# A change to a kernel

A Trainium2 kernel in raw Bass. Each change is traced through the code before it is run; then its result is given, and at the end why.

## The inputs

The reference program's inputs, by name, type and shape:

~~~text
L0_attn_x: float32 [4, 512, 256]
L0_attn_wq: float32 [256, 256]
L0_attn_wk: float32 [64, 256]
L0_attn_wv: float32 [64, 256]
L0_attn_wo: float32 [256, 256]
L0_ffn_SU_ug: float32 [256]
L0_ffn_SU_dp: float32 [1024]
L0_ffn_Wscale_ug: float32 [2048]
L0_ffn_Wscale_dp: float32 [256]
L0_ffn_W_up: float32 [1024, 256]
L0_ffn_W_gate: float32 [1024, 256]
L0_ffn_W_down: float32 [256, 1024]
L1_attn_weight_qkv: float32 [768, 256]
L1_attn_weight_out: float32 [256, 256]
L1_ffn_gate_weight: float32 [64, 256]
L1_ffn_e_score_correction_bias: float32 [64]
L1_ffn_gate_proj: float32 [64, 176, 256]
L1_ffn_up_proj: float32 [64, 176, 256]
L1_ffn_down_proj: float32 [64, 256, 176]
~~~

## The kernel

This version passes the check below. Parts that the changes do not touch are left out, as marked.

~~~python
import numpy as np
from contextlib import ExitStack
import concourse.bass as bass
from concourse import mybir
F32 = mybir.dt.float32
BF16 = mybir.dt.bfloat16
FP16 = mybir.dt.float16
U32 = mybir.dt.uint32
I32 = mybir.dt.int32
ALU = mybir.AluOpType
ACT = mybir.ActivationFunctionType
AX = mybir.AxisListType
P = 128
B, T, D = 4, 512, 256
TOK = B * T
NT = TOK // P
TPB = T // P
KD = D // P
# ... lines 19 to 28 left out
VW = 32
# ... lines 30 to 32 left out
SCALE1 = DH1 ** -0.5
NE, TOPK, NG, TOPG = 64, 8, 8, 4
EPG = NE // NG
INTER1 = 176
# ... lines 37 to 43 stand in the diff
NLOAD = NBLK
# ... lines 45 to 57 stand in the diff
def psum(ctx, nc, name, shape, dt=F32):
    return ctx.enter_context(nc.psum_tensor(name, shape, dt))
def sems(ctx, nc, *names):
    return [ctx.enter_context(nc.semaphore(n)) for n in names]
def prime(eng, *semaphores):
    for s in semaphores:
        eng.sem_inc(s, 1)
def apart(eng, sem):
    eng.sem_inc(sem, 1)
class Chain:
    def __init__(self, eng, sem):
        self.eng, self.sem, self.base, self.n = eng, sem, 0, 0
    def did(self, ins):
        ins.then_inc(self.sem, 1)
        self.n += 1
    def last(self):
        self.eng.wait_ge(self.sem, self.base + self.n)
    def step(self, ins):
        self.did(ins)
        self.last()
# ... lines 78 to 83 left out
class Late:
    COUNT = 10
    def __init__(self, ctx, nc):
        self.w_o = sbuf(ctx, nc, "l_w_o", [P, KD, D])
        self.w_r = sbuf(ctx, nc, "l_w_r", [P, KD, NE])
        self.w_qkv = sbuf(ctx, nc, "l_w_qkv", [P, KD, 3 * D])
        self.w_o1 = sbuf(ctx, nc, "l_w_o1", [P, KD, D])
        self.sums = sbuf(ctx, nc, "l_sums", [P, 3, P], BF16)
# ... lines 92 to 98 stand in the diff
            eng.dma_start(w[:, :, :], t[name].rearrange("(k p) i -> p k i", p=P)).then_inc(landed, 16)
        eng.dma_start(self.sums[:, :, :], t["sums"]).then_inc(landed, 16)
        eng.dma_start(self.bias[:, :], t["router_bias"].partition_broadcast(P)).then_inc(landed, 16)
        eng.dma_start(self.tok_id[:, :], t["tok_id"]).then_inc(landed, 16)
        eng.dma_start(self.iota[:, :], t["iota"].partition_broadcast(P)).then_inc(landed, 16)
        eng.dma_start(self.ids[:, :], t["ids"]).then_inc(landed, 16)
        eng.dma_start(self.iota_f[:, :], t["iota_f"].partition_broadcast(P)).then_inc(landed, 16)
class Ring:
    NS, NW, SOON, FIRST = 8, 16, 2, 8
    def __init__(self, ctx, nc, yn):
        self.w_gu = sbuf(ctx, nc, "e_w_gu", [P, self.NW, KD, 2 * INTER1])
        self.w_d = sbuf(ctx, nc, "e_w_d", [P, self.NW, 2, D])
        spare_gu = self.w_gu[:, self.FIRST:self.NW].rearrange("p s k i -> p (s k i)")
        spare_d = self.w_d[:, self.FIRST:self.NW].rearrange("p s k d -> p (s k d)")
        self.early_xT = spare_gu[:, 0:NT * KD * P].rearrange("p (n c) -> p n c", n=NT)
        self.early_logits = spare_gu[:, NT * KD * P:NT * (KD * P + NE)].rearrange("p (n e) -> p n e", n=NT)
        self.early = [spare_d[:, i * NT * NE:(i + 1) * NT * NE] for i in range(4)]
        self.x = yn[:, :, :].rearrange("p n d -> p (n d)")[:, 0:self.NS * ROW].rearrange("p (s c) -> p s c", c=ROW)
        self.x_in = sems(ctx, nc, *(f"e_x_in{i}" for i in range(self.NS)))
        self.w_in = sems(ctx, nc, *(f"e_w_in{i}" for i in range(self.FIRST)))
    def load(self, eng, t, e):
        s = e % self.NW
        eng.dma_start(self.w_gu[:, s].rearrange("p k i -> p (k i)"),
                      t["e_gu"][e].rearrange("p k i -> p (k i)")).then_inc(self.w_in[e % self.FIRST], 16)
        eng.dma_start(self.w_d[0:HI1, s].rearrange("p k d -> p (k d)"),
                      t["e_down"][e].rearrange("p k d -> p (k d)")).then_inc(self.w_in[e % self.FIRST], 16)
    def gather(self, eng, t, inv, j):
        eng.indirect_dma_start(self.x[:, j % self.NS, :], None, t["rows"],
                               bass.IndirectOffsetOnAxis(inv[:, j:j + 1], 0)).then_inc(self.x_in[j % self.NS], 16)
def layer0(nc, t, x_sb, yn, ident, late):
    ctx = ExitStack()
    with ctx:
# ... lines 131 to 141 left out
        mask = sbuf(ctx, nc, "a_mask", [P, T])
# ... lines 143 to 177 left out
        spare = probs[:, :, :].rearrange("p g c -> p (g c)")
# ... lines 179 to 192 left out
        ps_h = (ps_f[:, :], ps_t[:, :, :].rearrange("p a c -> p (a c)"))
        (id_in, const_in, mask_in, ones_in, late_in, had_in, wgu_in, wd_in, wqkv_in, scale_in, dve_step, pool_step,
         had_ready, had_copied, down_had, down_copied, w_ready, v_clear, var_ready, std_ready, rstd_ready,
# ... lines 196 to 209 stand in the diff
        k_loaded = sems(ctx, nc, "a_k_loaded0", "a_k_loaded1")
        block = ctx.enter_context(nc.Block())
        UNITS = [[(0, 0)], [(3, 0), (1, P)], [(2, 0)]]
# ... lines 213 to 215 left out
        def ffn_at(s):
            n, c = divmod(s - FFN0, 16)
            return (n, c) if 0 <= n < 2 * B and c < 12 else (None, None)
# ... lines 219 to 229 left out
        def load_k(eng, b):
            if b >= 2:
                eng.wait_ge(st_ready, (b - 1) * 32 * 3)
# ... lines 233 to 239 left out
        def _(sp):
# ... lines 241 to 252 left out
            sp.dma_start(mask[:, :], t["mask"]).then_inc(mask_in, 16)
            for r in range(2):
                sp.dma_start(kT[MROW:RQ, r], t["ones"].to_broadcast([NP_, HKV, T])).then_inc(ones_in, 16)
# ... lines 256 to 282 left out
            for n in range(STEPS + 1):
# ... lines 284 to 288 left out
                if m % TPB == 0 and m < STEPS:
                    for r in range(2):
                        sp.wait_ge(stored[r], (m + TPB) // 2 * 16)
# ... lines 292 to 306 stand in the diff
        def rotated(f):
            return (rot_dve if f in ON_DVE else rot_pool, turn(f) * STEPS_R + 3)
        def rotate(eng, E, f, did, done):
            rot_, rot_b_, rest_ = (rot, rot_b, rest) if f in ON_DVE else (p_rot, p_rot_b, p_rest)
            ch = Chain(eng, did)
            ch.base = turn(f) * STEPS_R
            eng.wait_ge(qkv_copied, (f + 1) * 2)
# ... lines 314 to 316 left out
            cos = rope[:, f % TPB, 0:1, :].to_broadcast([P, QK // HD, HD])
# ... lines 318 to 324 left out
            if f >= 2:
                eng.wait_ge(partsT_ready, f - 1)
# ... lines 327 to 331 left out
            E.tensor_tensor(heads[:, :, 2, :], rest3, heads[:, :, 1, :], ALU.subtract).then_inc(done, 1)
            eng.wait_ge(done, turn(f) + 1)
        def normalize_x(E, f, done):
            E.tensor_scalar(yn[:, f, :], x_sb[:, f, :], mv[:, f, 0:1], rstd[:, f:f + 1],
                            ALU.subtract, ALU.mult).then_inc(done, 1)
        @block.gpsimd
        def _(pool):
            pool.memset(parts[:, :, NP_ * QK:], 0.0).then_inc(pad_set, 1)
# ... lines 340 to 342 left out
            def split(n):
                pool.wait_ge(neg_ready, n + 1)
                if n >= 2:
                    pool.wait_ge(m_in, (n - 1) * NP_ * 16)
                mp = m_parts[:, n % 2]
                nc.gpsimd.tensor_copy(mp[:, 0, :], negmaxT[:, :]).then_inc(m_split, 1)
                pool.wait_ge(m_split, n * NP_ + 1)
                nc.gpsimd.tensor_tensor(m_rest[:, :], negmaxT[:, :], mp[:, 0, :], ALU.subtract)\
                  .then_inc(m_rested, 1)
                pool.wait_ge(m_rested, n + 1)
                nc.gpsimd.tensor_copy(mp[:, 1, :], m_rest[:, :]).then_inc(m_split, 1)
                pool.wait_ge(m_split, n * NP_ + 2)
                nc.gpsimd.tensor_tensor(mp[:, 2, :], m_rest[:, :], mp[:, 1, :], ALU.subtract)\
                  .then_inc(m_split, 1)
# ... lines 357 to 372 left out
        def _(act):
            act.dma_start(x_sb[:, 0:TPB, :], t["x"][0:T, :].rearrange("(i p) d -> p i d", p=P)).then_inc(x_in[0], 16)
            act.dma_start(ident[:, :], t["ident"]).then_inc(id_in, 16)
# ... lines 376 to 381 left out
            act.wait_ge(warm_set, 1)
            nc.scalar.activation(warm[:, :], warm[:, :], ACT.Sqrt).then_inc(warm_set, 1)
# ... lines 384 to 451 left out
            act.wait_ge(half_ready, 1)
            for s in range(END):
# ... lines 454 to 457 left out
                if y is not None:
                    act.wait_ge(pv_done, y + 1)
                    if y:
                        act.wait_ge(yT_ready, y)
                    nc.scalar.activation(y_raw[:, :], ps_y[:, :], ACT.Copy).then_inc(y_copied, 1)
# ... lines 463 to 484 left out
        def _(dve):
# ... lines 486 to 503 left out
            V.memset(warm[:, :], 1.0).then_inc(warm_set, 1)
# ... lines 505 to 517 left out
            V.tensor_scalar(half_g[:, :], ws_ug[:, 1, :], 0.5, None, ALU.mult).then_inc(half_ready, 1)
            dve.wait_ge(half_ready, 1)
            V.tensor_tensor(half_gu[:, :], half_g[:, :], ws_ug[:, 0, :], ALU.mult).then_inc(half_ready, 1)
            dve.wait_ge(half_ready, 2)
            dve.wait_ge(mask_in, 16)
            def down_piece(n):
                if n == 0:
                    dve.wait_ge(down_copied, 4)
                if n < 6:
                    h, src, dst = 1 << n // 2, (wd_a, wd_raw, wd_a)[n // 2], (wd_raw, wd_a, wd_raw)[n // 2]
# ... lines 528 to 536 left out
                else:
                    s = slice((n - 8) * 4, (n - 7) * 4)
                    V.tensor_tensor(w_down[:, s, :], wd_raw[:, s, :],
                                    ws_dp.rearrange("p (a d) -> p a d", a=1).to_broadcast([P, 4, D]),
                                    ALU.mult).then_inc(w_ready, 1)
# ... lines 542 to 552 left out
            def normalize(y):
                dve.wait_ge(yT_ready, y + 1)
                y4 = ps_t[:, :, :].rearrange("p a (j c) -> p a j c", c=VW)
                V.reciprocal(rden[:, :, :], y4[:, :, :, HD]).then_inc(den_ready, 1)
                dve.wait_ge(den_ready, y + 1)
# ... lines 558 to 560 left out
                V.tensor_tensor(o[:, :, G, :, h, :], y4[:, :, :, 0:HD],
                                rden[:, :, :].rearrange("p a (j c) -> p a j c", c=1)
                                .to_broadcast([P, TPB, 4, HD]), ALU.mult).then_inc(norm_done, 1)
            def gate(n, i):
                dve.wait_ge(th_ready, n * NI0 + i + 1)
                V.scalar_tensor_tensor(th[:, i % 2, :], th[:, i % 2, :], 1.0, ps_f[:, 0:HALF],
                                       ALU.add, ALU.mult).then_inc(g_ready, 1)
# ... lines 568 to 570 left out
                V.scalar_tensor_tensor(hT[:, i, :], ps_f[:, HALF:2 * HALF], half_gu[:, i:i + 1],
                                       th[:, i % 2, :], ALU.mult, ALU.mult).then_inc(h_ready, 1)
            def add(n, i):
                f = n * 2 + i
                dve.wait_ge(down_ready, f + 1)
                V.tensor_tensor(x_sb[:, f, :], x_sb[:, f, :], ps_f[:, 0:D], ALU.add).then_inc(added, 1)
# ... lines 577 to 601 left out
        def _(pe):
# ... lines 603 to 631 left out
            def parts_T(f):
                pe.wait_ge(parts_dve if f in ON_DVE else parts_pool, turn(f) + 1)
# ... lines 634 to 641 left out
            pe.wait_ge(pad_set, 1)
# ... lines 643 to 677 left out
            def max_scores(i, u):
# ... lines 679 to 689 left out
                for a, c in MUNITS[u]:
                    ins = nc.tensor.matmul(ps_s[:, x % 2, c:c + (a + 1) * P],
                                           qT[0:MROW, n % NQ, g, a * P:(a + 1) * P],
                                           kT[0:MROW, b % 2, g, 0:(a + 1) * P], start=True, stop=True,
                                           skip_group_check=True)
                ins.then_inc(max_ready, 1)
            def key_scores(i, u):
# ... lines 697 to 705 left out
                for a, c in UNITS[u]:
                    nc.tensor.matmul(ps_e[:, x % 2, c:c + T - a * P], kT[:, b % 2, g, a * P:(a + 1) * P],
                                     qT[:, n % NQ, g, a * P:T], start=True, stop=False,
                                     skip_group_check=True)
# ... lines 710 to 712 left out
            def values(y, u):
                n, G = divmod(y, 2)
                b = n // REP
                if u == 0:
                    if y:
                        pe.wait_ge(y_copied, y)
# ... lines 719 to 728 left out
            def transpose_y(y):
                pe.wait_ge(y_copied, y + 1)
                if y:
                    pe.wait_ge(norm_done, y)
# ... lines 733 to 736 left out
                ins.then_inc(yT_ready, 1)
            def transpose_max(n):
# ... lines 739 to 742 left out
                if y > 0:
                    pe.wait_ge(norm_done, min(y, 2 * STEPS))
                if n:
                    pe.wait_ge(neg_ready, n)
                nc.tensor.transpose(ps_t[0:HKV * TPB, 0, :],
                                    headmax[:, n % 2].rearrange("p g a -> p (g a)"),
                                    ident[:, :]).then_inc(mT_ready, 1)
# ... lines 750 to 812 left out
def layer1_front(nc, t, x_sb, yn, ident, late, xT, logits, qkv1):
    ctx = ExitStack()
    with ctx:
# ... lines 816 to 829 left out
        (step, yT_ready, yT_copied, o_ready, x_added, var_ready, std_ready, rstd_ready, xn_dve, xn_pool,
         xn_stored, xT_ready, xT_copied, r_ready, r_copied) = sems(
# ... lines 832 to 839 left out
        def normalize(E, n, done):
            E.tensor_scalar(xn[:, n, :], x_sb[:, n, :], mv[:, n, 0:1], rstd[:, n:n + 1],
                            ALU.subtract, ALU.mult).then_inc(done, 1)
# ... lines 843 to 855 left out
        def _(act):
            def copy_yT(n):
                act.wait_ge(yT_ready, n + 1)
# ... lines 859 to 865 left out
            def copy_xT(n):
                act.wait_ge(xT_ready, n + 1)
                nc.scalar.activation(xT[:, n, :], ps_xT[:, n % 2, 0:D], ACT.Copy).then_inc(xT_copied, 1)
            def copy_r(n):
                act.wait_ge(r_ready, n + 1)
                nc.scalar.activation(logits[:, n, :], ps_r[:, n % 2, 0:NE], ACT.Copy).then_inc(r_copied, 1)
# ... lines 872 to 887 left out
        def _(dve):
# ... lines 889 to 896 left out
            for n in range(NT):
                b, a = divmod(n, TPB)
                dve.wait_ge(o_ready, n + 1)
                V.tensor_tensor(x_sb[:, n, :], x_sb[:, n, :], ps_o[:, n % 2, 0:D], ALU.add).then_inc(x_added, 1)
# ... lines 901 to 915 left out
        def _(pe):
            def transpose_y(n):
# ... lines 918 to 922 left out
                ins.then_inc(yT_ready, 1)
# ... lines 924 to 939 left out
            def router(n):
# ... lines 941 to 943 left out
                for k in range(KD):
                    ins = nc.tensor.matmul(ps_r[:, n % 2, 0:NE], xT[:, n, k * P:(k + 1) * P], w_r[:, k, :],
# ... lines 946 to 948 left out
            for n in range(NT + AHEAD):
# ... lines 950 to 952 left out
                    output(n)
                if n >= AHEAD:
                    transpose_x(n - AHEAD)
# ... lines 956 to 968 stand in the diff
        w, picked = (x.rearrange("p (n e) -> p n e", e=NE) for x in ring.early[0:2])
        ta, tb = ring.early[2:4]
# ... lines 971 to 977 stand in the diff
        hi = sbuf(ctx, nc, "d_hi", [P, NT * NG, 4])
        lo = sbuf(ctx, nc, "d_lo", [P, NT * NG, 4])
        hi2 = sbuf(ctx, nc, "d_hi2", [P, NT * NG, 2])
# ... lines 981 to 990 left out
        slot_i = sbuf(ctx, nc, "d_slot_i", [P, NT * 8], I32)
        pos_i = sbuf(ctx, nc, "d_pos_i", [P, 2, NT * 8], I32)
        be = sbuf(ctx, nc, "d_be", [P, 4])
        be_i = sbuf(ctx, nc, "d_be_i", [P, 4], I32)
        done = sbuf(ctx, nc, "d_done", [1, NE])
        oh_1, oh_p = (x.bitcast(FP16).rearrange("p (i k c) -> p i k c", i=2, k=EIGHT) for x in (ta, tb))
        oh_b2 = sbuf(ctx, nc, "d_oh_b", [P, NOH - 1, EIGHT, NLOAD], FP16)
        oh_b = [oh_b2[:, 0], oh_b2[:, 1],
# ... lines 999 to 1004 stand in the diff
        (inv_ready, step, sig_done, sel_ready, tot_ready, cum_ready, sum_ready, pos_ready, oh_equal, oh_ready, oh_scaled, oh_used, be_ready, be_moved,
         w_ready, w_out, zeroed, cleared, qkv_ready, qkv_copied) = sems(
            ctx, nc, *("d_" + s for s in (
                "inv_ready step sig_done sel_ready tot_ready cum_ready sum_ready pos_ready oh_equal oh_ready oh_scaled oh_used be_ready be_moved "
# ... lines 1009 to 1015 stand in the diff
            sp.dma_start(t["rows"][TOK:TOK + P, :], zeros[:, :]).then_inc(cleared, 16)
            sp.wait_ge(w_ready, NT)
            sp.dma_start(t["rows"][0:TOK, D:ROW].rearrange("(n p) e -> p n e", p=P), w[:, :, :])\
              .then_inc(w_out, 16)
            for e in range(ring.FIRST):
                ring.load(sp, t, e)
            sp.wait_ge(be_ready, 1)
            for r in range(2):
                sp.dma_start(t["segments"].rearrange("(a p r) -> r p a", p=P, r=2)[r], be_i[:, 2 * r:2 * r + 2],
                             allow_slow_non_contiguous=True).then_inc(be_moved, 16)
            sp.dma_start(t["segments_f"].rearrange("(c p) -> p c", p=P), be[:, :],
                         allow_slow_non_contiguous=True).then_inc(be_moved, 16)
            sp.wait_ge(be_moved, 48)
            sp.dma_start(seg_expert[:, :], t["segments"].rearrange("(a c) -> a c", a=1))\
              .then_inc(be_moved, 16)
            for r in range(2):
                sp.dma_start(expert_f[r * SEG:(r + 1) * SEG, :],
                             t["segments_f"][r * 2 * P:(r + 1) * 2 * P].partition_broadcast(SEG)).then_inc(be_moved, 16)
            sp.wait_ge(be_moved, 96)
# ... lines 1035 to 1040 stand in the diff
            for j in range(ring.SOON):
                ring.gather(pool, t, inv, j)
        @block.scalar
        def _(act):
            nc.scalar.activation(sc[:, :, :], logits[:, :, :], ACT.Sigmoid).then_inc(sig_done, 1)
# ... lines 1046 to 1050 left out
            def scale(i):
                act.wait_ge(oh_equal, i + 1)
                if i >= 2:
                    act.wait_ge(oh_used, (i - 1) * EIGHT)
# ... lines 1055 to 1079 left out
        def _(dve):
# ... lines 1081 to 1136 left out
            V.tensor_scalar(wsum[:, :], wsum[:, :], RSCALE, None, ALU.mult).then_inc(sum_ready, 1)
# ... lines 1138 to 1145 left out
            ch.step(V.tensor_scalar(done[:, :], done[:, :], 2.0 ** 23, None, ALU.add))
            ch.step(V.tensor_scalar(last[:, :], done[:, :], -2.0 ** 23, None, ALU.add))
            dve.wait_ge(cum_ready, 1)
            tt(val[:, :, :], ps_cum[:, :, :].rearrange("p a (n e) -> p (a n) e", e=NE),
               base.rearrange("p (a e) -> p a e", a=1).to_broadcast([P, NT, NE]), ALU.add)
            for i in range(NT):
                ch.did(V.max(v8[:, i, :], val[:, i, :]))
            ch.last()
            ch.step(V.tensor_scalar(slot_i[:, :], v8[:, :, :].rearrange("p n k -> p (n k)"),
                                    -1.0 - CHOSEN, None, ALU.add))
            ch.did(V.tensor_scalar(pos_i[:, 0, :], slot_i[:, :], P - 1, None, ALU.bitwise_and))
# ... lines 1157 to 1162 stand in the diff
                V.tensor_tensor(out.rearrange("p k (c r) -> p k c r", r=2),
                                iota[:, 0:n].rearrange("p (a c r) -> p a c r", a=1, r=2).to_broadcast(shape),
                                pos2[:, a, i * EIGHT:(i + 1) * EIGHT, :].rearrange("p k (a r) -> p k a r", a=1)
                                .to_broadcast(shape), ALU.is_equal).then_inc(done, 1)
            for i in range(NT):
                if i >= 2:
                    dve.wait_ge(oh_scaled, i - 1)
                equal(oh_1[:, i % 2], 0, i, P, oh_equal)
# ... lines 1171 to 1191 stand in the diff
                if n >= 2 and c == 0 and k == 0:
                    pe.wait_ge(qkv_copied, n - 1)
                ins = nc.tensor.matmul(ps_qkv[:, n % 2, c, 0:384], xT[:, n, k * P:(k + 1) * P],
# ... lines 1195 to 1210 left out
            for a in range(2):
                nc.tensor.matmul(ps_cum[:, a, :], sums[:, 0, :],
                                 selb[:, a * half:(a + 1) * half, :].rearrange("p n e -> p (n e)"),
                                 start=True, stop=False, skip_group_check=True)
                last = (a + 1) * half - 1
                for i in range(last):
                    first = max(a * half, i + 1)
                    n = last + 1 - first
                    nc.tensor.matmul(ps_cum[:, a, (first - a * half) * NE:512].rearrange(
                                         "p (n e) -> p n e", e=NE),
                                     sums[:, 1, :], selb[:, i:i + 1, :].to_broadcast([P, n, NE]),
                                     start=False, stop=False, skip_group_check=True)
                ins = nc.tensor.matmul(ps_cum[:, a, :], sums[:, 2, :],
                                       selb[:, a * half:(a + 1) * half, :].rearrange("p n e -> p (n e)"),
                                       start=False, stop=True, skip_group_check=True)
# ... lines 1226 to 1247 stand in the diff
        xT = sbuf(ctx, nc, "e_xT", [P, 2, 2, KD * P])
        pick = sbuf(ctx, nc, "e_pick", [P, NE])
        weight = sbuf(ctx, nc, "e_weight", [P, NQ])
# ... lines 1251 to 1253 left out
        y = sbuf(ctx, nc, "e_y", [P, NY, D])
        s_gu = sbuf(ctx, nc, "e_s_gu", [P, 2, KD, 2 * INTER1])
        s_d = sbuf(ctx, nc, "e_s_d", [HI1, 2, 2, D])
        prod = sbuf(ctx, nc, "e_prod", [P, B, D])
# ... lines 1258 to 1263 stand in the diff
        ps_gu = psum(ctx, nc, "e_ps_gu", [P, 2, 512])
        ps_hT = psum(ctx, nc, "e_ps_hT", [P, 512])
        ps_y = psum(ctx, nc, "e_ps_y", [P, 2, 512])
        ps_yT = psum(ctx, nc, "e_ps_yT", [P, 512])
        ps_o = psum(ctx, nc, "e_ps_o", [P, 512])
        (w_ready, xT_ready, xT_copied, weighed, gu_ready, silu_ready, h_ready, hT_ready,
         hT_copied, y_ready, y_copied, waits, step, w_copied, s_ready, e_ready, y1_ready, yT_ready,
         yT_copied, o_ready) = sems(
            ctx, nc, *("e_" + s for s in (
                "w_ready xT_ready xT_copied weighed gu_ready silu_ready h_ready hT_ready "
                "hT_copied y_ready y_copied waits step w_copied s_ready e_ready y1_ready yT_ready "
                "yT_copied o_ready").split()))
        y_out = sems(ctx, nc, *(f"e_y_out{i}" for i in range(NY)))
# ... lines 1277 to 1296 stand in the diff
            return 4 * (j // 2) + j % 2 + (5 if j + 2 < NBLK else 3)
        def part(j):
            n, x = divmod(j, BPN)
            if x < 3 * B:
                return n, x // 3, (0, 1, 3)[x % 3]
            x -= 3 * B + 1
            if x < 0:
                return n, B - 1, 5
# ... lines 1305 to 1327 stand in the diff
                pool.wait_ge(xT_ready, j - NS + 1)
                pool.wait_ge(weighed, j - NS + 1)
                apart(pool, waits)
                ring.gather(pool, t, inv, j)
            for j in range(ring.SOON, NS):
# ... lines 1333 to 1342 stand in the diff
                if i + NS + LEAD < NBLK:
                    pool.wait_ge(gu_ready, i + 1)
                    refill(i + NS + LEAD)
                if i >= BEHIND:
                    store(i - BEHIND)
        @block.scalar
        def _(act):
            def silu(j):
# ... lines 1351 to 1353 left out
                nc.scalar.activation(sg[:, j % 2, :], ps_gu[:, j % 2, 0:INTER1], ACT.Silu)\
                  .then_inc(silu_ready, 1)
            def copy_y(j):
                act.wait_ge(y_ready, j + 1)
                act.wait_ge(weighed, j + 1)
                if j >= NY:
                    act.wait_ge(y_out[j % NY], j // NY * 16)
                nc.scalar.activation(y[:, j % NY, :], ps_y[:, j % 2, 0:D], ACT.Copy,
                                     scale=weight[:, j % NQ:j % NQ + 1]).then_inc(y_copied, 1)
# ... lines 1363 to 1376 left out
            for m in range(PAIRED + 1):
                two = (2 * m, 2 * m + 1)
                if m < PAIRED:
                    for j in two:
# ... lines 1381 to 1384 left out
                        if k == 5:
                            act.wait_ge(s_ready, n * B + B)
# ... lines 1387 to 1396 left out
            for i in range(NT):
                act.wait_ge(yT_ready, i + 1)
# ... lines 1399 to 1402 left out
            for i in range(NT):
                act.wait_ge(*done_of(i))
                act.dma_start(t["out"][i * P:(i + 1) * P, :], x_sb[:, i, :]).then_inc(stored, 16)
            act.wait_ge(stored, NT * 16)
        @block.vector
        def _(dve):
            V = nc.vector
            ch = Chain(dve, step)
            def copy_x(m):
                dve.wait_ge(xT_ready, 2 * m + 2)
                V.tensor_copy(xT[:, m % 2].rearrange("p a c -> p (a c)"), ps_xT[:, :]).then_inc(xT_copied, 1)
            def weigh(j):
                if j >= NQ:
                    dve.wait_ge(y_copied, j - NQ + 1)
# ... lines 1417 to 1421 left out
            def gate(j):
# ... lines 1423 to 1425 left out
                V.tensor_tensor(h[:, j % 2, :], sg[:, j % 2, :], ps_gu[:, j % 2, INTER1:2 * INTER1],
                                ALU.mult).then_inc(h_ready, 1)
# ... lines 1428 to 1432 left out
            def attention(n, l, k):
# ... lines 1434 to 1465 left out
                if k == 8:
                    V.tensor_reduce(qkv1[:, l * TPB + n, 0:D], prod[:, 0:m, :].rearrange("p m d -> p d m"),
                                    AX.X, ALU.add).then_inc(y1_ready, 1)
            def add_attention(q):
                i = ON_DVE[q]
                dve.wait_ge(o_ready, q + 1)
                V.tensor_tensor(x_sb[:, i, :], x_sb[:, i, :], ps_out[q % 2][:, 0:D], ALU.add).then_inc(o_added, 1)
# ... lines 1473 to 1476 left out
            for m in range(PAIRED):
# ... lines 1478 to 1482 left out
                if m + 2 < PAIRED:
                    copy_x(m + 2)
                copy_h(m)
# ... lines 1486 to 1492 stand in the diff
                    ch.step(V.tensor_scalar(turns[:, :], turns[:, :], 2.0 ** 23, None, ALU.add))
# ... lines 1494 to 1511 stand in the diff
                pe.wait_ge(x_in[j % NS], (j // NS + 1) * 16)
                if j >= 2 and j % 2 == 0:
                    pe.wait_ge(xT_copied, j // 2)
                for k in range(KD):
                    c = j % 2 * KD * P + k * P
                    ins = nc.tensor.transpose(ps_xT[:, c:c + P],
                                              x[:, j % NS, k * P:(k + 1) * P], ident[:, :])
                ins.then_inc(xT_ready, 1)
            def expert_of(j):
                return pe.value_load(seg_expert[0:1, 2 * j:2 * j + 1], min_val=0, max_val=NE - 1)
# ... lines 1522 to 1542 left out
            def down(j, expert):
# ... lines 1544 to 1546 left out
                if j >= 2:
                    pe.wait_ge(y_copied, j - 1)
# ... lines 1549 to 1559 left out
            for m in range(PAIRED + 1):
# ... lines 1561 to 1571 left out
                    for j in two:
                        transpose_x(j + 4)
                if m < PAIRED:
# ... lines 1575 to 1581 stand in the diff
                for k in range(KD):
                    ins = nc.tensor.transpose(ps_turned[q % 2][:, k * P:(k + 1) * P],
                                              qkv1[:, order[q], k * P:(k + 1) * P], ident[:, :])
                ins.then_inc(yT_ready, 1)
# ... lines 1586 to 1591 left out
            pe.wait_ge(y1_ready, NT)
            turn_y(0)
            for q in range(len(ON_DVE)):
                turn_y(q + 1)
# ... lines 1596 to 1612 stand in the diff
    with ctx:
        x_sb = sbuf(ctx, nc, "x_sb", [P, NT, D])
        yn = sbuf(ctx, nc, "yn", [P, NT, D])
        ident = sbuf(ctx, nc, "ident_sb", [P, P])
        late = Late(ctx, nc)
        layer0(nc, t, x_sb, yn, ident, late)
        ring = Ring(ctx, nc, yn)
        qkv1 = sbuf(ctx, nc, "qkv1", [P, NT, 3 * D])
        inv = sbuf(ctx, nc, "inv", [P, NLOAD], U32)
        dst = sbuf(ctx, nc, "dst", [P, NLOAD], U32)
# ... lines 1623 to 1631 stand in the diff
    while h.shape[0] < P:
        h = np.block([[h, h], [h, -h]])
    c["had"] = np.stack([h / 16, -h / 16, h / 32], axis=1).astype(np.float32)
    c["ident"] = np.eye(P, dtype=np.float32)
    causal = np.where(np.arange(P)[None, :] > np.arange(P)[:, None], -3e38, 0.0)
    c["mask"] = np.concatenate([np.zeros((P, T - P)), causal], axis=1).astype(np.float32)
    c["causal"] = causal.T.astype(np.dtype("bfloat16"))
    before = np.arange(P)[:, None] < np.arange(P)[None, :]
    c["sums"] = np.stack([before, np.ones((P, P)), CHOSEN * np.eye(P)], axis=1).astype(np.dtype("bfloat16"))
    n = np.arange(NT)[None, :]
    c["tok_id"] = ((1 + (np.arange(P)[:, None] + P * (n % (NT // 2))) / 1024.0)
                   * 2.0 ** (n // (NT // 2) - 7)).astype(np.float32)
# ... lines 1644 to 1650 stand in the diff
    theta = (1.0 / 10000.0 ** (np.arange(0, HD, 2, dtype=np.float32) / HD)).astype(np.float32)
    freqs = np.arange(T, dtype=np.float32)[:, None] * theta[None, :]
    cos = np.repeat(np.cos(freqs), 2, axis=1)
    sin = np.stack([-np.sin(freqs), np.sin(freqs)], axis=-1).reshape(T, HD)
    c["rope"] = np.stack([cos, sin], axis=1).astype(np.float32).reshape(TPB, P, 2, HD)\
# ... lines 1656 to 1690 left out
~~~

## The check

Each version is built for the chip and then run in the instruction-level simulator with its race detector on. The run must end, and the outputs must be finite and agree with the reference within bounds. A version can fail by a data race, a semaphore race, a deadlock, NaN or inf, wrong values, a read of memory that it has not written, or a refusal by the build. The simulator fills memory that was never written with NaN and refuses most reads of bytes that still belong to an earlier tile.

## Change 1, to the kernel above

~~~diff
--- before.py
+++ after.py
@@ -37,7 +37,6 @@
 HI1 = INTER1 // 2
 RSCALE = 2.5
 SEG = P // 2
-PARTS = 4
 NBLK = (TOK * TOPK + NE * SEG) // P
 BPN = 40
 assert NBLK == TPB * BPN
@@ -45,13 +44,16 @@
 ROW = D + NE
 CHOSEN = 65536
 assert NBLK * P < CHOSEN
+EARLY_ROWS, EARLY_BATCHES = 2, 3
+EARLY_TILES = tuple(i for i in range(NT) if i % TPB < EARLY_BATCHES)
 SCATTERS = 8
 SCRATCH = {
     "qk_parts": ((B, NP_ * 2 + 2, P, T), BF16),
     "rows": ((TOK + P, ROW), F32),
-    "y4": ((PARTS * (TOK + P), D), F32),
+    "y8": ((TOK * TOPK + NLOAD * P, D), F32),
     "segments": ((4 * P,), I32),
     "segments_f": ((4 * P,), F32),
+    "latest": ((P,), F32),
 }
 def sbuf(ctx, nc, name, shape, dt=F32):
     return ctx.enter_context(nc.sbuf_tensor(name, shape, dt))
@@ -92,7 +94,7 @@
         self.bias = sbuf(ctx, nc, "l_bias", [P, NE])
         self.tok_id = sbuf(ctx, nc, "l_tok_id", [P, NT])
         self.iota = sbuf(ctx, nc, "l_iota", [P, NLOAD], FP16)
-        self.ids = sbuf(ctx, nc, "l_ids", [P, 7])
+        self.ids = sbuf(ctx, nc, "l_ids", [P, 6])
         self.iota_f = sbuf(ctx, nc, "l_iota_f", [P, NE])
     def load(self, eng, t, landed):
         for w, name in ((self.w_o, "woT"), (self.w_r, "routerT"), (self.w_qkv, "w_qkv1T"), (self.w_o1, "wo1T")):
@@ -196,14 +198,14 @@
          xn_dve, xn_pool, xT_ready, xT_copied, qkv_ready, qkv_copied, parts_dve, parts_pool,
          partsT_ready, staged, gu_ready, th_ready, g_ready, h_ready, down_ready, added,
          max_ready, max_done, mT_ready, neg_ready, m_rested, m_split, m_in, st_ready, exp_done, pv_done,
-         y_copied, yT_ready, den_ready, norm_done, rot_dve, rot_pool, half_ready, warm_set, pad_set, y4_clear) = sems(
+         y_copied, yT_ready, den_ready, norm_done, rot_dve, rot_pool, half_ready, warm_set, pad_set) = sems(
             ctx, nc, *("a_" + s for s in (
                 "id_in const_in mask_in ones_in late_in had_in wgu_in wd_in wqkv_in scale_in dve_step pool_step "
                 "had_ready had_copied down_had down_copied w_ready v_clear var_ready std_ready rstd_ready "
                 "xn_dve xn_pool xT_ready xT_copied qkv_ready qkv_copied parts_dve parts_pool "
                 "partsT_ready staged gu_ready th_ready g_ready h_ready down_ready added "
                 "max_ready max_done mT_ready neg_ready m_rested m_split m_in st_ready exp_done pv_done "
-                "y_copied yT_ready den_ready norm_done rot_dve rot_pool half_ready warm_set pad_set y4_clear").split()))
+                "y_copied yT_ready den_ready norm_done rot_dve rot_pool half_ready warm_set pad_set").split()))
         x_in = sems(ctx, nc, *(f"a_x_in{b}" for b in range(B)))
         q_loaded = sems(ctx, nc, *(f"a_q_loaded{i}" for i in range(NQ)))
         stored = sems(ctx, nc, "a_stored0", "a_stored1")
@@ -292,15 +294,8 @@
                     load_k(sp, m // TPB)
                 if NQ <= m < STEPS:
                     load_q(m)
-                if n == 0:
-                    sp.wait_ge(mask_in, 16)
-                if n <= NT:
-                    sp.dma_start(t["y4"].rearrange("(n p k) d -> n p k d", p=P, k=PARTS)[n],
-                                 mask[:, 0:D].rearrange("p (k d) -> p k d", k=1).to_broadcast([P, PARTS, D]))\
-                      .then_inc(y4_clear, 16)
             late.load(sp, t, late_in)
             sp.wait_ge(late_in, late.COUNT * 16)
-            sp.wait_ge(y4_clear, (NT + 1) * 16)
         ON_DVE = (0, 2, 3)
         def turn(f):
             return ON_DVE.index(f) if f in ON_DVE else f - sum(d < f for d in ON_DVE)
@@ -956,13 +951,13 @@
                 if n > AHEAD:
                     router(n - AHEAD - 1)
             router(NT - 1)
-def layer1_routing(nc, t, late, ring, logits, xT, qkv1, seg_expert, expert_f, inv, dst, last):
+def layer1_routing(nc, t, late, ring, logits, xT, qkv1, seg_expert, expert_f, inv, dst, last, latest):
     ctx = ExitStack()
     with ctx:
         NOH, EIGHT = 3, 8
         w_qkv, sums, bias = late.w_qkv, late.sums, late.bias
         tok_id, iota = late.tok_id, late.iota
-        seg_id, pad_id = late.ids[:, 0:4], late.ids[:, 4:7]
+        seg_id, pad_id = late.ids[:, 0:4], late.ids[:, 4:6]
         warm = sbuf(ctx, nc, "d_warm", [P, 1])
         zeros = sbuf(ctx, nc, "d_zeros", [P, ROW])
         v8 = sbuf(ctx, nc, "d_v8", [P, NT, 8])
@@ -971,7 +966,9 @@
         is_pad = sbuf(ctx, nc, "d_is_pad", [P, NLOAD])
         code = sbuf(ctx, nc, "d_code", [P, NLOAD])
         token = sbuf(ctx, nc, "d_token", [P, NLOAD], I32)
+        rank = sbuf(ctx, nc, "d_rank", [P, NLOAD], I32)
         row = sbuf(ctx, nc, "d_row", [P, NLOAD])
+        pad_row = sbuf(ctx, nc, "d_pad_row", [P, NLOAD])
         sc = sbuf(ctx, nc, "d_sc", [P, NT, NE])
         s4 = sbuf(ctx, nc, "d_s4", [P, NT, NE])
         val = s4
@@ -999,6 +996,7 @@
                 sc[:, :, :].rearrange("p n e -> p (n e)").bitcast(FP16)[:, 0:EIGHT * NLOAD]
                 .rearrange("p (k c) -> p k c", k=EIGHT)]
         pos2 = sbuf(ctx, nc, "d_pos2", [P, 2, NT * 8, 2], FP16)
+        none = sbuf(ctx, nc, "d_none", [P, P], FP16)
         ps_inv = psum(ctx, nc, "d_ps_inv", [P, 4, 512])
         ps_cum, ps_tot = ps_inv[:, 0:2, :], ps_inv[:, 2, :]
         ps_qkv = psum(ctx, nc, "d_ps_qkv", [P, 2, 2, 512])
@@ -1009,7 +1007,8 @@
                 "w_ready w_out zeroed cleared qkv_ready qkv_copied").split()))
         block = ctx.enter_context(nc.Block())
         SELECTED, SPREAD = 8, 12
-        inverse = ps_inv[:, 3, 0:NLOAD]
+        def inverse(k):
+            return ps_inv[:, k // 2, k % 2 * NLOAD:(k % 2 + 1) * NLOAD]
         @block.sync
         def _(sp):
             sp.wait_ge(zeroed, 1)
@@ -1035,6 +1034,7 @@
         @block.gpsimd
         def _(pool):
             pool.memset(zeros[:, :], 0.0).then_inc(zeroed, 1)
+            pool.memset(none[:, :], 0.0).then_inc(zeroed, 1)
             pool.wait_ge(w_out, 16)
             pool.wait_ge(cleared, 16)
             pool.wait_ge(inv_ready, 1)
@@ -1157,6 +1157,7 @@
             ch.step(V.tensor_scalar(pos_i[:, 1, :], slot_i[:, :], 7, None, ALU.logical_shift_right))
             V.tensor_copy(pos2[:, :, :, :], pos_i[:, :, :].rearrange("p a (j r) -> p a j r", r=1)
                           .to_broadcast([P, 2, NT * 8, 2])).then_inc(pos_ready, 1)
+            ch.did(V.tensor_reduce(latest[:, :], v8[:, :, TOPK - EARLY_ROWS], AX.X, ALU.max))
             dve.wait_ge(pos_ready, 1)
             def equal(out, a, i, n, done):
                 shape = [P, EIGHT, n // 2, 2]
@@ -1171,21 +1172,23 @@
                 if i >= NOH:
                     dve.wait_ge(oh_used, (i - NOH + 1) * EIGHT)
                 equal(oh_b[i % NOH], 1, i, NLOAD, oh_ready)
+            ch.did(V.tensor_scalar(pad_row[:, :], iota[:, :], float(P), pad_id[:, 1:2], ALU.mult, ALU.add))
             dve.wait_ge(oh_used, NT * 8)
-            ch.step(V.tensor_copy(code[:, :], inverse))
+            ch.step(V.tensor_copy(code[:, :], inverse(0)))
+            for k in range(1, EIGHT):
+                ch.step(V.scalar_tensor_tensor(code[:, :], inverse(k), 4.0 ** k, code[:, :], ALU.mult, ALU.add))
             ch.did(V.tensor_scalar(is_pad[:, :], code[:, :], 0.0, None, ALU.is_equal))
             bits = code[:, :].bitcast(I32)
             ch.step(V.tensor_scalar(token[:, :], bits, 13, 2 * 1024 - 1,
                                     ALU.logical_shift_right, ALU.bitwise_and))
             V.scalar_tensor_tensor(inv[:, :], is_pad[:, :], pad_id[:, 0:1], token[:, :],
                                    ALU.mult, ALU.add).then_inc(inv_ready, 1)
-            ch.step(V.scalar_tensor_tensor(row[:, :], is_pad[:, :], pad_id[:, 0:1], token[:, :], ALU.mult, ALU.add))
-            by_parity = (x.rearrange("p (j a) -> p j a", a=2) for x in (dst[:, :], row[:, :]))
-            place, source = by_parity
-            for a in range(2):
-                ch.did(V.tensor_scalar(place[:, :, a], source[:, :, a], float(PARTS), pad_id[:, 1 + a:2 + a],
-                                       ALU.mult, ALU.add))
-            ch.last()
+            ch.did(V.tensor_scalar(rank[:, :], bits, 24, None, ALU.logical_shift_right))
+            ch.step(V.tensor_tensor(pad_row[:, :], pad_row[:, :], is_pad[:, :], ALU.mult))
+            ch.step(V.scalar_tensor_tensor(row[:, :], token[:, :], float(TOPK), rank[:, :],
+                                           ALU.mult, ALU.add))
+            ch.step(V.scalar_tensor_tensor(dst[:, :], row[:, :], -60.0, pad_row[:, :],
+                                           ALU.add, ALU.add))
         @block.tensor
         def _(pe):
             def qkv_part(n, c, k):
@@ -1226,22 +1229,28 @@
             ins.then_inc(cum_ready, 1)
             for n in range(SELECTED, SPREAD):
                 qkv(n)
+            pe.wait_ge(zeroed, 2)
+            pe.wait_ge(oh_ready, 1)
+            for b in range(4):
+                nc.tensor.matmul(ps_inv[:, b, 0:2 * NLOAD], none[:, :],
+                                 oh_b[0][:, 0:2, :].rearrange("p k c -> p (k c)"),
+                                 start=True, stop=False, skip_group_check=True)
             for j in range(NT * 8):
                 i, k = divmod(j, EIGHT)
                 if k == 0:
                     pe.wait_ge(oh_scaled, i + 1)
                     pe.wait_ge(oh_ready, i + 1)
-                nc.tensor.matmul(inverse, oh_p[:, i % 2, k, :], oh_b[i % NOH][:, k, :],
-                                 start=(j == 0), stop=(j == NT * 8 - 1), skip_group_check=True).then_inc(oh_used, 1)
+                nc.tensor.matmul(inverse(k), oh_p[:, i % 2, k, :], oh_b[i % NOH][:, k, :],
+                                 start=False, stop=(i == NT - 1), skip_group_check=True).then_inc(oh_used, 1)
                 if k == EIGHT - 1:
                     qkv_part(SPREAD + i // 4, i % 4 // KD, i % KD)
-def layer1_experts(nc, t, ident, late, ring, x_sb, qkv1, seg_expert, expert_f, inv, dst, last):
+def layer1_experts(nc, t, ident, late, ring, x_sb, qkv1, seg_expert, expert_f, inv, dst, last, latest):
     ctx = ExitStack()
     with ctx:
         NS, NW, NY, NQ = ring.NS, ring.NW, SCATTERS, 8
         PAIRED = NBLK // 2
-        LEAD, BEHIND = 2, 4
-        COUNTED_AT = 100
+        LEAD, BEHIND, NF = 2, 4, ring.FIRST
+        FIRST_ROWS_AT = 100
         PAIRS = B * (B + 1) // 2
         iota, w_o = late.iota_f, late.w_o1
         w_gu, w_d, x, x_in, w_in = ring.w_gu, ring.w_d, ring.x, ring.x_in, ring.w_in
@@ -1258,6 +1267,7 @@
         s1 = sbuf(ctx, nc, "e_s1", [P, PAIRS, H1])
         e1 = sbuf(ctx, nc, "e_e1", [P, PAIRS, H1])
         mx = sbuf(ctx, nc, "e_mx", [P, H1])
+        bound = sbuf(ctx, nc, "e_bound", [1, 1])
         turns = sbuf(ctx, nc, "e_turns", [1, SCATTERS])
         yT = xT[:, 0].rearrange("p a (k c) -> p a k c", k=KD)
         ps_xT = psum(ctx, nc, "e_ps_xT", [P, 512])
@@ -1277,20 +1287,38 @@
         block = ctx.enter_context(nc.Block())
         spare_gu = w_gu[:, 0:NW - 1].rearrange("p s k i -> p (s k i)")
         spare_d = w_d[:, 0:NW - 1].rearrange("p s k d -> p (s k d)")
-        TWO = 2 * PARTS * D
-        y4 = [spare[:, f * TWO:(f + 1) * TWO].rearrange("p (i k d) -> p i k d", i=2, k=PARTS)
-              for spare, n in ((spare_gu, 5), (spare_d, 3)) for f in range(n)]
-        rows4 = t["y4"][0:TOK * PARTS].rearrange("(i p k) d -> p i k d", p=P, k=PARTS)
+        y8 = [spare[:, f * TOPK * D:(f + 1) * TOPK * D] for spare, n in ((spare_gu, 5), (spare_d, 3)) for f in range(n)]
+        LATER = TOPK - EARLY_ROWS
+        rows8 = t["y8"][0:TOK * TOPK].rearrange("(i p k) d -> i p k d", p=P, k=TOPK)
+        early8 = qkv1[:, :, 3 * D - EARLY_ROWS * D:3 * D]
+        spare = seg_expert[0:1, 3 * P:4 * P].bitcast(F32)
+        scattered = seg_expert[0:1, 3 * P - 1:3 * P]
         filled = seg_expert[0:1, 3 * P - 1 - NY:3 * P - 1]
         ps_turned, ps_out = (ps_yT, ps_hT), (ps_o, ps_xT)
         (summed, o_added, x_done_a, x_done_b, stored) = sems(
             ctx, nc, "e_summed", "e_o_added", "e_x_done_a", "e_x_done_b", "e_stored")
-        ON_PE = (NT - 2, NT - 1)
-        ON_DVE = range(NT - 2)
-        def landed(eng, f):
-            eng.wait_ge(w_in[f], NE // ring.FIRST * 32 + 16)
+        early_in, = sems(ctx, nc, "e_early_in")
+        EARLY_COUNT = 32 + len(EARLY_TILES) * 16
+        def landed_y8(i):
+            return w_in[i % NF], NE // ring.FIRST * 32 + (i // NF + 1) * 16
+        ON_PE = (1, 4, 7, 10, 12, 14)
+        ON_DVE = [i for i in range(NT) if i not in ON_PE]
         def done_of(i):
-            return (x_done_b, ON_PE.index(i) + 1) if i in ON_PE else (x_done_a, i // 2 + 1)
+            return (x_done_b, ON_PE.index(i) + 1) if i in ON_PE else (x_done_a, ON_DVE.index(i) + 1)
+        def add_up(eng, E, i, ch, done):
+            f = i % NF
+            eng.wait_ge(*landed_y8(i))
+            def fold(n, other):
+                ch.step(E.tensor_tensor(y8[f][:, 0:n * D], y8[f][:, 0:n * D], other, ALU.add))
+            if i in EARLY_TILES:
+                fold(EARLY_ROWS, early8[:, i, :])
+                fold(LATER - 4, y8[f][:, 4 * D:LATER * D])
+            else:
+                fold(4, y8[f][:, 4 * D:8 * D])
+            fold(2, y8[f][:, 2 * D:4 * D])
+            fold(1, y8[f][:, D:2 * D])
+            eng.wait_ge(o_added, ON_DVE.index(i) + 1)
+            E.tensor_tensor(x_sb[:, i, :], x_sb[:, i, :], y8[f][:, 0:D], ALU.add).then_inc(done, 1)
         def gate_up_copied(j):
             return j + 1 if j < 2 else 4 * (j // 2) - 2 + j % 2 + 1
         def down_copied(j):
@@ -1305,23 +1333,41 @@
             return (n, x // 6, 6 + x % 6) if x < 6 * B else (n, 0, None)
         @block.sync
         def _(sp):
-            def weights_in(e):
+            def landed(e):
                 sp.wait_ge(w_in[e % ring.FIRST], (e // ring.FIRST + 1) * 32)
                 sp.sem_inc(w_ready, 1)
             for e in range(ring.FIRST - 1):
-                weights_in(e)
+                landed(e)
             for e in range(ring.FIRST, NE):
                 if e >= NW:
                     blocks = sp.value_load(last[0:1, e - NW:e - NW + 1], min_val=1, max_val=NBLK)
                     sp.wait_ge(y_ready, blocks)
                 ring.load(sp, t, e)
-                weights_in(e - 1)
-            weights_in(NE - 1)
+                landed(e - 1)
+                if e == ring.FIRST + 1:
+                    sp.dma_start(t["latest"].rearrange("(p a) -> p a", a=1), latest[:, :],
+                                 allow_slow_non_contiguous=True).then_inc(early_in, 16)
+                if e == NW - 1:
+                    sp.wait_ge(early_in, 16)
+                    sp.dma_start(spare, t["latest"].rearrange("(a p) -> a p", a=1)).then_inc(early_in, 16)
+            landed(NE - 1)
+            sp.wait_ge(y1_ready, EARLY_BATCHES * B)
+            first_rows = sp.value_load(scattered, min_val=16, max_val=NBLK // NY * 16)
+            for b in range(NY):
+                sp.wait_ge(y_out[b], first_rows)
+            for i in EARLY_TILES:
+                sp.dma_start(early8[:, i, :].rearrange("p (k d) -> p k d", d=D), rows8[i, :, LATER:TOPK, :])\
+                  .then_inc(early_in, 16)
             counts = [sp.value_load(filled[0:1, b:b + 1], min_val=16, max_val=NBLK // NY * 16) for b in range(NY)]
             for b in range(NY):
                 sp.wait_ge(y_out[b], counts[b])
-            for f in range(ring.FIRST):
-                sp.dma_start(y4[f], rows4[:, 2 * f:2 * f + 2]).then_inc(w_in[f], 16)
+            for i in range(NT):
+                f = i % NF
+                if i >= NF:
+                    sp.wait_ge(*done_of(i - NF))
+                n = LATER if i in EARLY_TILES else TOPK
+                sp.dma_start(y8[f][:, 0:n * D].rearrange("p (k d) -> p k d", d=D), rows8[i, :, 0:n, :])\
+                  .then_inc(w_in[f], 16)
         @block.gpsimd
         def _(pool):
             def refill(j):
@@ -1333,10 +1379,8 @@
                 ring.gather(pool, t, inv, j)
             def store(j):
                 pool.wait_ge(y_copied, j + 1)
-                if j >= 2:
-                    pool.wait_ge(y_out[(j - 2) % NY], ((j - 2) // NY + 1) * 16)
-                pool.indirect_dma_start(t["y4"], bass.IndirectOffsetOnAxis(dst[:, j:j + 1], 0),
-                                        y[:, j % NY, :], None, compute_op=ALU.add).then_inc(y_out[j % NY], 16)
+                pool.indirect_dma_start(t["y8"], bass.IndirectOffsetOnAxis(dst[:, j:j + 1], 0),
+                                        y[:, j % NY, :], None).then_inc(y_out[j % NY], 16)
             for j in range(NS, NS + LEAD):
                 refill(j)
             for i in range(NBLK + BEHIND):
@@ -1486,7 +1530,13 @@
                 if m + 2 < PAIRED:
                     weigh(j + 4)
                     weigh(j + 5)
-                if j == COUNTED_AT:
+                if j == FIRST_ROWS_AT:
+                    dve.wait_ge(early_in, 32)
+                    ch.step(V.tensor_reduce(bound[:, :], spare, AX.X, ALU.max))
+                    ch.step(V.tensor_scalar(bound[:, :], bound[:, :], -1.0 - CHOSEN - (SCATTERS * P - 1) / 2,
+                                            1.0 / (SCATTERS * P), ALU.add, ALU.mult))
+                    ch.step(V.tensor_scalar(bound[:, :], bound[:, :], 2.0 ** 23, None, ALU.add))
+                    ch.step(V.tensor_scalar(scattered, bound[:, :], 1.0 - 2.0 ** 23, 16.0, ALU.add, ALU.mult))
                     ch.step(V.tensor_tensor(turns[:, :], last[0:1, NE - 1:NE].to_broadcast([1, NY]), iota[0:1, 0:NY],
                                             ALU.subtract))
                     ch.step(V.tensor_scalar(turns[:, :], turns[:, :], (NY - 1) / 2, 1.0 / NY, ALU.add, ALU.mult))
@@ -1494,18 +1544,15 @@
                     ch.step(V.tensor_scalar(filled, turns[:, :], -2.0 ** 23, 16.0, ALU.add, ALU.mult))
             for q in range(len(ON_DVE)):
                 add_attention(q)
-            for f in range(NT // 2):
-                if 2 * f in ON_PE:
-                    continue
-                landed(dve, f)
-                ch.step(V.tensor_tensor(y4[f][:, :, 0:2, :], y4[f][:, :, 0:2, :], y4[f][:, :, 2:4, :], ALU.add))
-                ch.step(V.tensor_tensor(y4[f][:, :, 0, :], y4[f][:, :, 0, :], y4[f][:, :, 1, :], ALU.add))
-                dve.wait_ge(o_added, 2 * f + 2)
-                V.tensor_tensor(x_sb[:, 2 * f:2 * f + 2, :], x_sb[:, 2 * f:2 * f + 2, :], y4[f][:, :, 0, :], ALU.add)\
-                 .then_inc(x_done_a, 1)
-            for n, i in enumerate(ON_PE):
-                dve.wait_ge(summed, n + 1)
-                V.tensor_tensor(x_sb[:, i, :], x_sb[:, i, :], ps_gu[:, n % 2, 0:D], ALU.add).then_inc(x_done_b, 1)
+            dve.wait_ge(early_in, EARLY_COUNT)
+            for i in range(NT):
+                if i in ON_DVE:
+                    add_up(dve, V, i, ch, x_done_a)
+                else:
+                    n = ON_PE.index(i)
+                    dve.wait_ge(summed, n + 1)
+                    V.tensor_tensor(x_sb[:, i, :], x_sb[:, i, :], ps_gu[:, n % 2, 0:D], ALU.add)\
+                     .then_inc(x_done_b, 1)
         @block.tensor
         def _(pe):
             def transpose_x(j):
@@ -1575,7 +1622,7 @@
                     for j in two:
                         transpose_h(j)
                 oldest, now = now, after
-            order = list(ON_DVE) + list(ON_PE)
+            order = ON_DVE + list(ON_PE)
             def turn_y(q):
                 if q >= 2:
                     pe.wait_ge(yT_copied, q - 1)
@@ -1596,17 +1643,22 @@
                 if q >= 2:
                     pe.wait_ge(o_added, q - 1)
                 output(q, ps_out[q % 2][:, 0:D], True)
+            pe.wait_ge(early_in, EARLY_COUNT)
             for n, i in enumerate(ON_PE):
+                f = i % NF
                 q = len(ON_DVE) + n
                 if q + 1 < NT:
                     turn_y(q + 1)
                 if n >= 2:
                     pe.wait_ge(x_done_b, n - 1)
                 output(q, ps_gu[:, n % 2, 0:D], False)
-                landed(pe, i // 2)
-                for k in range(PARTS):
-                    ins = nc.tensor.matmul(ps_gu[:, n % 2, 0:D], ident[:, :], y4[i // 2][:, i % 2, k, :],
-                                           start=False, stop=(k == PARTS - 1))
+                pe.wait_ge(*landed_y8(i))
+                for k in range(TOPK):
+                    row = y8[f][:, k * D:(k + 1) * D]
+                    if i in EARLY_TILES and k >= LATER:
+                        row = early8[:, i, (k - LATER) * D:(k - LATER + 1) * D]
+                    ins = nc.tensor.matmul(ps_gu[:, n % 2, 0:D], ident[:, :], row,
+                                           start=False, stop=(k == TOPK - 1))
                 ins.then_inc(summed, 1)
 def kernel_program(nc, t):
     ctx = ExitStack()
@@ -1623,9 +1675,10 @@
         seg_expert = sbuf(ctx, nc, "seg_expert", [1, 4 * P], I32)
         expert_f = sbuf(ctx, nc, "expert_f", [P, 2 * P])
         last = sbuf(ctx, nc, "last", [1, NE], I32)
+        latest = sbuf(ctx, nc, "latest_slot", [P, 1])
         layer1_front(nc, t, x_sb, yn, ident, late, ring.early_xT, ring.early_logits, qkv1)
-        layer1_routing(nc, t, late, ring, ring.early_logits, ring.early_xT, qkv1, seg_expert, expert_f, inv, dst, last)
-        layer1_experts(nc, t, ident, late, ring, x_sb, qkv1, seg_expert, expert_f, inv, dst, last)
+        layer1_routing(nc, t, late, ring, ring.early_logits, ring.early_xT, qkv1, seg_expert, expert_f, inv, dst, last, latest)
+        layer1_experts(nc, t, ident, late, ring, x_sb, qkv1, seg_expert, expert_f, inv, dst, last, latest)
 def constants():
     c = {}
     h = np.array([[1.0]])
@@ -1644,7 +1697,7 @@
     c["iota_f"] = np.arange(NE).astype(np.float32)
     p = np.arange(P)[:, None]
     c["ids"] = np.concatenate([2 * p + np.array([0, 2 * P, 1, 2 * P + 1]),
-                               p + TOK, p // SEG + np.array([0, 2])], axis=1).astype(np.float32)
+                               p + np.array([TOK, TOK * TOPK + 60])], axis=1).astype(np.float32)
     c["iota"] = np.arange(NLOAD).astype(np.float16)
     c["ones"] = np.ones((1, HKV, T)).astype(np.dtype("bfloat16"))
     c["identb"] = np.eye(P).astype(np.dtype("bfloat16"))
~~~

### Trace

1. The hunks in order.
 - Constants: `PARTS` goes. `EARLY_ROWS, EARLY_BATCHES = 2, 3`, `EARLY_TILES` (12 tiles), DRAM `y8` and `latest` arrive.
 - `Late.ids` narrows from 7 to 6 columns.
 - layer0: the clearing of `y4` and semaphore `y4_clear` go.
 - Routing: new `rank`, `pad_row`, `none`; `inverse(k)` now spans four banks of `ps_inv`; pool adds a memset; DVE writes `latest`, sums `code`, builds `dst`; PE adds four zeroing matmuls.
 - Experts: `y8` slots, `early8` inside `qkv1`, `spare` and `scattered` inside `seg_expert`, `early_in`, new `ON_PE`/`ON_DVE`, `add_up`.
 - sp: `latest` round trip, early loads, 16 tile loads. pool: the scatter loses its accumulate and its j-2 wait.
 - DVE: `scattered` at j = 100, new tail. PE: eight row matmuls per tile.
 - Program and constants: `latest_slot`, `ids`.

2. layer0. `y4` was cleared because scatters added into it. `y8` is not cleared, so every row read must be scattered. The removed `sp.wait_ge(mask_in, 16)` guarded only the clearing reads of `mask`; DVE keeps its own wait on 16.

3. Routing PSUM. `inverse(k)` is bank k//2, columns 0:160 or 160:320, within 512. Do two groups in a bank destroy each other's bits? Only the four dummy matmuls have `start=True`; each covers columns 0:320 of one bank with zeros, setting the bits. The 128 later ones have `start=False`, so they add. The Trainium skill's PSUM page states this: one `first_mm`, then accumulation where bits are set.

4. Banks 0 and 1 also hold `ps_cum`. Could the dummies overwrite it before DVE reads it? PE first runs `pe.wait_ge(oh_ready, 1)`. That increment needs `pos2`, from `slot_i`, from `v8`, from `val`, the reader of `ps_cum`. That read precedes. The readers of `ps_tot` in bank 2 are in omitted lines; the printed `done`/`last` arithmetic precedes the `val` computation on DVE.

5. The dummies read `none` (FP16, [128,128]) and `oh_b[0]` (320 columns). `zeroed` reaches 2 after both memsets. Could sp's `wait_ge(zeroed, 1)` be met by the second memset? Each Pool core does its share of the first before the second, and completion needs all eight cores, so the first finishes first. `oh_b[0]` is rewritten at i = 3 after `oh_used >= 8`; those eight matmuls follow the dummies, and matmuls complete in program order.

6. Decoding. `tok_id` is (1+m/1024)·2^(h-7), exact in FP16, biased exponent 120+h. Times 4^k it becomes 120+h+2k, so `bits >> 24` is 60+k, and `bits >> 13 & 2047` is h·1024+m. For k = 7, h = 1: 135 >> 1 = 67, rank 7. `dst = token*8 + 60+k - 60`. Each slot has one nonzero k, so the sum is exact. A pad slot has code 0, rank 0: -60 + 128c + p + 16444 = 16384 + 128c + p, at most 36863; `y8` has 16384 + 160·128 = 36864 rows. All indices are unique and in bounds.

7. Chain waits. `pad_row` and `is_pad` are `did`, and the next `step` waits for the full count. `rank` is `did` and is covered by the `pad_row` step before `row`. `dst` ends with a step.

8. `latest` is the maximum over NT of `v8[:, :, 6]`. With descending values, ranks 6 and 7 are the two earliest slots of a token, so the maximum bounds every early row. `scattered`: (s-511.5)/1024, rounded, plus 1, times 16. s = 20479 gives 19.4995, 19, 320, the `max_val`. s = 10000 gives 9.27, 9, 160. Below 2^23 the spacing is 0.5, so an s under about 256 would give 8; the maximum over 2048 tokens of a seventh slot sits far higher.

9. Does `y_out[b] >= first_rows` mean those scatters landed? `copy_y` waits `y_out[j % NY] >= j // NY * 16` before block j, so j and j+8 are never in flight together. With 160 blocks every semaphore reaches 320, so no hang. Removing the j-2 wait matters only to accumulates; rows are now distinct.

10. `early_in`: the first DMA gives 16, which sp waits for at e = 15; the second gives 32, which DVE waits for at j = 100. Can the early loads satisfy that wait? They are issued after `y1_ready >= 12`. The twelfth comes with n = 2, l = 3, k = 8: x = 13+20 = 33, j = 113, later on DVE. So neither that wait nor sp's `value_load(scattered)` comes too early. The total is 32 + 12·16 = 224 = `EARLY_COUNT`.

11. `early8` is `qkv1[:, :, 256:768]`. Is K or V of tiles with i % 4 < 3 still needed? By the printed indexing a batch n uses tiles l·4+n; n = 0..2 are finished at 12. PE's later transposes read 0:256 only. `spare` is columns 384:512 of `seg_expert`, `filled` 375:383, `scattered` 383; experts use 0:320. Disjoint.

12. `y8` slots: 5·2048 = 10240 of 15·704 = 10560, and 3·2048 = 6144 of 15·512 = 7680; the final weight slot stays outside, and the loads follow the `counts` waits. `landed_y8`: 8·32 = 256, then 272 for tiles 0..7 and 288 for 8..15. Tile 12 reuses slot 4 after `done_of(4)` = `x_done_b >= 2`, raised after PE's matmuls for tile 4.

13. Tail cycle? DVE reaches tile 1 after tile 0 and waits `summed >= 1`; PE raises it after `EARLY_COUNT` and 272. PE n = 2 waits `x_done_b >= 1`. Tile 8 needs `x_done_a >= 1`, from tile 0. At the end, tile 14 (n = 5) needs slot 6's `done_of(6)` and `x_done_b >= 4`, from tile 10. Progress is monotone. An early tile folds 2+2+2+1, taking all eight rows; a full one folds 4+2+1.

14. Space: `rank`, `pad_row`, `none` and small tiles add about 1.5 KiB in routing; the total cannot be formed from the printed lines. The riskiest new access is the early read of `y8` beside scatters in flight, closed by the `first_rows` waits and by distinct rows; the overwrite of `qkv1` is closed by `y1_ready >= 12`. No fault stands, so the forecast is a pass, with omitted lines and space as the remaining doubt.

Verdict before the run: it passes the check (chance of passing: 80 in 100).

### Result

The version passed the check. It also gave the right result on a Trainium2 chip.

## Why change 1 passed

A near version read memory that it had not written, or went out of bounds:

~~~text
RuntimeError: Attempt to read data for psum tensor d_ps_inv (id: 11) accessed memory that's potentially conflicting with
  - c_ps_o (line 61, 
~~~

From that version to this one:

~~~diff
--- before.py
+++ after.py
@@ -1230,4 +1230,10 @@
             for n in range(SELECTED, SPREAD):
                 qkv(n)
+            pe.wait_ge(zeroed, 2)
+            pe.wait_ge(oh_ready, 1)
+            for b in range(4):
+                nc.tensor.matmul(ps_inv[:, b, 0:2 * NLOAD], none[:, :],
+                                 oh_b[0][:, 0:2, :].rearrange("p k c -> p (k c)"),
+                                 start=True, stop=False, skip_group_check=True)
             for j in range(NT * 8):
                 i, k = divmod(j, EIGHT)
~~~

The place that could most easily break is `ps_inv`. The inverse is now summed in eight pieces, two to a bank, and every matmul that sums it has `start=False`. In banks 0 to 2 `ps_cum` and `ps_tot` were written earlier. Bank 3 has no other writer printed under this name.

The four matmuls with `none` keep this right. Each has `start=True`, covers columns 0:320 of one bank on all 128 partitions, and writes zeros. `pe.wait_ge(zeroed, 2)` orders them after the memset of `none`, and `pe.wait_ge(oh_ready, 1)` after the first `oh_b[0]`. The later matmuls then add to zeros.

The near version lacks just these lines. Its message reports a read through `d_ps_inv` of memory still conflicting with `c_ps_o`. Likely this is bank 3, reached by a `start=False` matmul; the message names neither bank nor instruction. Before the change `start=(j == 0)` opened the single group in bank 3.

The deciding rule is in the Trainium skill's PSUM page: a matmul without `first_mm` adds where the bit is set, and `first_mm` clears the bits of the whole bank. So a `start=True` on each piece would not do while its neighbour is open. By that rule the near version would also add onto old sums in banks 0 and 1; no run of it on a chip is shown.

The trace in hindsight. Step 3 decided it: four `start=True` matmuls of zeros, one a bank, then 128 matmuls that add. Step 5 closed the operands of those four: `zeroed` at 2, `oh_b[0]` held until `oh_used` reaches 8. Recounted, 2·160 = 320 columns, the pad rows end at 36863 of 36864, and `rank`, `pad_row` and `none` take 640 + 640 + 256 = 1536 bytes. 

Step 3 asked about the bits and not whose bytes the banks held before, which is what the near version's message is about. Step 4 rested on left-out readers of `ps_tot`, and step 14 left the space total open. The result settles that the build has room and that the outputs agree, on the chip too.

To carry over. When one PSUM accumulation group is split into several that share banks, check for each bank that, after the last matmul of any earlier use of it, a `start=True` matmul on the same partitions comes before the first `start=False` one of the new groups (it clears the bits of the whole bank, so that a later matmul overwrites where the bit is clear), or that the columns to be summed were set to zero after that earlier use, and that no later `start=True` in that bank clears an open group.
